# A change to a kernel

A Trainium2 kernel in raw Bass. Each change is traced through the code before it is run; then its result is given, and at the end why.

## The inputs

From the reference program:

~~~python
kernel_name = 'mk_prb_d1_jaxref_r4_5a2ba7'
_drawn_inputs = setup_inputs
def setup_inputs(seed: int=0):
    np.random.seed(seed)
    _w = jnp.asarray
    def _L0_attn_setup():
        import jax, jax.numpy as jnp
        import numpy as np
        DIM = 512
        N_HEADS = 16
        KV_RANK = 128
        NOPE = 128
        ROPE = 64
        VDIM = 128
        QK_HEAD = NOPE + ROPE
        THETA = 10000.0
        EPS = 1e-06
        SCALE = QK_HEAD ** (-0.5)
        NEG_INF = -1e+30
        def precompute_freqs(seq_len, head_dim, theta=THETA):
            freqs = 1.0 / theta ** (np.arange(0, head_dim, 2, dtype=np.float32) / head_dim)
            ang = np.outer(np.arange(seq_len, dtype=np.float32), freqs)
            return (jnp.asarray(np.cos(ang)), jnp.asarray(np.sin(ang)))
        def apply_rope(x, cos, sin):
            x2 = x.reshape(*x.shape[:-1], -1, 2)
            x0, x1 = (x2[..., 0], x2[..., 1])
            c = cos[None, :, None, :]
            s = sin[None, :, None, :]
            r0 = x0 * c - x1 * s
            r1 = x0 * s + x1 * c
            return jnp.stack([r0, r1], axis=-1).reshape(x.shape)
        def rmsnorm(x, w, eps=EPS):
            rms = jnp.sqrt(jnp.mean(x * x, axis=-1, keepdims=True) + eps)
            return x / rms * w
        key = jax.random.key(seed)
        ks = jax.random.split(key, 5)
        B, S = (2, 512)
        sc = lambda n: 1.0 / np.sqrt(n)
        return {'x': jax.random.normal(ks[0], (B, S, DIM), jnp.float32), 'wq': jax.random.normal(ks[1], (N_HEADS * QK_HEAD, DIM), jnp.float32) * sc(DIM), 'wkv_a': jax.random.normal(ks[2], (KV_RANK + ROPE, DIM), jnp.float32) * sc(DIM), 'wkv_b': jax.random.normal(ks[3], (N_HEADS * (NOPE + VDIM), KV_RANK), jnp.float32) * sc(KV_RANK), 'wo': jax.random.normal(ks[4], (DIM, N_HEADS * VDIM), jnp.float32) * sc(N_HEADS * VDIM), 'kv_norm_w': jnp.ones((KV_RANK,), jnp.float32)}
    _L0_attn_in = _L0_attn_setup()
    def _L0_ffn_setup():
        import jax, jax.numpy as jnp
        import numpy as np
        B, S, D_IN, D_OUT = (4, 512, 512, 512)
        EPS = 1e-10
        key = jax.random.key(seed)
        kx, kw, kb = jax.random.split(key, 3)
        x = jax.random.normal(kx, (B, S, D_IN), dtype=jnp.float32)
        weight = jax.random.normal(kw, (D_OUT, D_IN), dtype=jnp.float32) * 0.02
        bias = jax.random.normal(kb, (D_OUT,), dtype=jnp.float32) * 0.02
        return {'x': x, 'weight': weight, 'bias': bias}
    _L0_ffn_in = _L0_ffn_setup()
    _d = {'L0_attn_x': _L0_attn_in['x'], 'L0_attn_wq': _L0_attn_in['wq'], 'L0_attn_wkv_a': _L0_attn_in['wkv_a'], 'L0_attn_wkv_b': _L0_attn_in['wkv_b'], 'L0_attn_wo': _L0_attn_in['wo'], 'L0_attn_kv_norm_w': _L0_attn_in['kv_norm_w'], 'L0_ffn_weight': _L0_ffn_in['weight'], 'L0_ffn_bias': _L0_ffn_in['bias']}
    _x0 = _d['L0_attn_x']
    _d['L0_attn_x'] = jax.random.normal(jax.random.fold_in(jax.random.key(seed), 1), (1, 2048, 512), dtype=_x0.dtype)
    del _x0
    return _d
def setup_inputs(seed=0):
    import zlib
    import numpy as np
    out = dict(_drawn_inputs(seed))
    spreads = {'L0_attn_kv_norm_w': (1.0, 0.2)}
    factors = {'L0_ffn_bias': 3.017}
    for name, (base, spread) in spreads.items():
        noise = np.random.default_rng([zlib.crc32(name.encode()), seed]).standard_normal(out[name].shape)
        drawn = base * np.exp(spread * noise) if base else spread * noise
        out[name] = jnp.asarray(drawn.astype(out[name].dtype))
    for name, factor in factors.items():
        out[name] = (out[name] * factor).astype(out[name].dtype)
    return out
~~~

## The kernel

This version passes the check below. Parts that the changes do not touch are left out, as marked.

~~~python
from contextlib import ExitStack
import numpy as np
import concourse.bass as bass
from concourse import mybir
ALU = mybir.AluOpType
ACT = mybir.ActivationFunctionType
AXX = mybir.AxisListType.X
F32 = mybir.dt.float32
F32R = mybir.dt.float32r
BF16 = mybir.dt.bfloat16
ENG = mybir.EngineType
P = 128
S = 2048
D = 512
H = 16
NOPE = 128
ROPE = 64
HALF = ROPE // 2
RANK = 128
VDIM = 128
QK = NOPE + ROPE
IT = D // P
CW = 512
NCH = S // CW
QB = CW // P
NT = S // P
SCALE = float(QK) ** -0.5
MASKED = -1.0e30
# ... lines 29 to 35 stand in the diff
    if isinstance(value, int) and value <= 0:
        return
    eng.wait_ge(sem, value)
def heads_before(pos):
    j, m, p = pos
    return H * j + 2 * m + p
def tiles_before(pos):
    j, m, p = pos
    return QB * H * (j * (j + 1) // 2) + QB * (j + 1) * (2 * m + p)
def rows_before(pos):
    return QB * heads_before(pos)
def pairs_before(pos):
    j, m, p = pos
    return (H // 2) * j + m
def tiles_of(pos):
    return QB * (pos[0] + 1)
def first_of_chunk(pos):
    return isinstance(pos[1], int) and pos[1:] == (0, 0)
def first_row(pos, k):
    return max(0, k - QB * pos[0])
# ... lines 56 to 62 stand in the diff
        step((j, m + 1, 0), (j, m, 1), (j, m + 1, 1))
    for j in range(NCH):
        step((j, 0, 0), (j - 1, H // 2 - 1, 1) if j else None, (j, 0, 1))
        if j == 0:
            two_steps(0, 0)
        with nc.Fori(0 if j else 1, H // 2 - 1, engines=[engine]) as m:
            two_steps(j, m)
        step((j, H // 2 - 1, 1), (j, H // 2 - 1, 0), (j + 1, 0, 0) if j + 1 < NCH else None)
    step(None, (NCH - 1, H // 2 - 1, 1), None)
def build_prepare(nc, t, keep, stored):
    with ExitStack() as ctx:
        def sb(name, shape, dt=F32):
            return ctx.enter_context(nc.sbuf_tensor(name, shape, dt))
        def ps(name, shape):
            return ctx.enter_context(nc.psum_tensor(name, shape, F32))
        def sem(name):
            return ctx.enter_context(nc.semaphore(name))
        ident, xT, residual = keep["ident"], keep["xT"], keep["acc0"]
        Wq, Wp, Wv = keep["Wq"], keep["Wp"], keep["Wv"]
        w_ffn = sb("w_ffn", [P, IT, D])
        ffnT_h = sb("ffnT_h", [P, IT, D], F32R)
        ffnT_l = sb("ffnT_l", [P, IT, D], F32R)
        w_kva = sb("w_kva", [96, 2, D])
        kvaT_h = sb("kvaT_h", [P, IT, 192], F32R)
        kvaT_l = sb("kvaT_l", [P, IT, 192], F32R)
        rows = sb("rows", [1, D + RANK])
        ones = sb("ones", [P, P])
        bias_all = sb("bias_all", [P, D])
        norm_all = sb("norm_all", [P, RANK])
        wsum = sb("wsum", [P, 8])
        minus_half = sb("minus_half", [P, QB])
        x_in = sb("x_in", [P, QB, D])
        xhat = sb("xhat", [P, QB, D])
        xb = sb("xb", [P, QB, D])
        stats = sb("stats", [P, QB, 6])
        moments = sb("moments", [P, QB, 2])
        var_eps = sb("var_eps", [P, QB])
        rstd = sb("rstd", [P, QB])
# ... lines 101 to 111 left out
        wqn = [sb(f"wqn{i}", [P, D]) for i in range(2)]
        wqn_h = [sb(f"wqn_h{i}", [P, D], F32R) for i in range(2)]
        wqn_l = [sb(f"wqn_l{i}", [P, D], F32R) for i in range(2)]
        wqp = sb("wqp", [P, D])
        wqp_h = sb("wqp_h", [P, D], F32R)
        wqp_l = sb("wqp_l", [P, D], F32R)
# ... lines 118 to 122 left out
        woT_h = sb("woT_h", [P, D], F32R)
        woT_l = sb("woT_l", [P, D], F32R)
        w_flat = w_ffn[:, :, :].rearrange("p a i -> p (a i)")
        w_pos = residual[:, :, :].rearrange("p a i -> p (a i)")
        w_neg = xb[:, :, :].rearrange("p a i -> p (a i)")
# ... lines 128 to 130 left out
        pF = [ps(f"pF{i}", [P, D]) for i in range(2)]
# ... lines 132 to 136 left out
        s_w = sem("s_w")
        s_ones = sem("s_ones")
        s_bcast = sem("s_bcast")
        s_bcast_out = sem("s_bcast_out")
        s_abs = sem("s_abs")
        s_total = sem("s_total")
        s_thr = sem("s_thr")
        s_tern = sem("s_tern")
# ... lines 145 to 150 left out
        s_x = sem("s_x")
        s_stats = sem("s_stats")
        s_moments = sem("s_moments")
        s_var = sem("s_var")
        s_rstd = sem("s_rstd")
        s_xhat = sem("s_xhat")
        s_xb = sem("s_xb")
        s_xT = sem("s_xT")
# ... lines 159 to 205 left out
        def _(sp):
# ... lines 207 to 212 left out
            sp.dma_start(x_in[:, :, :], x_chunks[NCH - 1]).then_inc(s_x, 16)
# ... lines 214 to 219 left out
            sp.dma_start(keep["cosT"][:, :], t["cosT"][0]).then_inc(s_tables, 16)
            sp.dma_start(keep["sinT"][:, :], t["sinT"][0]).then_inc(s_tables, 16)
            def round_(c, first, more):
                d = c * -1 + (NCH - 1)
                for k in range(QB):
                    n, h = QB * c + k, c * -QB + (H - 1 - k)
                    if more or k < 2:
# ... lines 227 to 230 left out
                    if k == 0 and more:
                        sp.wait_ge(s_xhat, QB * (c + 1))
                        sp.wait_ge(s_xb, QB * (c + 1))
                        sp.dma_start(x_in[:, :, :], x_chunks[d - 1]).then_inc(s_x, 16)
                    if k == 1 and more:
# ... lines 236 to 246 left out
                    if k == 2 and more:
# ... lines 248 to 251 left out
        def _(pool):
            def low_parts(c, k):
# ... lines 254 to 256 left out
                pool.tensor_tensor(wkb_l[i][:, :, :], wkb[i][:, :, :], wkb_h[i][:, :, :].bitcast(F32),
                                   ALU.subtract).then_inc(s_low, 1)
                pool.wait_ge(s_high, 3 * n + 2)
                pool.wait_ge(s_low, 3 * n + 1)
                pool.tensor_tensor(wqp_l[half, :], wqp[half, :], wqp_h[half, :].bitcast(F32),
                                   ALU.subtract).then_inc(s_low, 1)
                pool.wait_ge(s_high, 3 * n + 3)
                pool.wait_ge(s_low, 3 * n + 2)
                pool.tensor_tensor(wqn_l[i][:, :], wqn[i][:, :], wqn_h[i][:, :].bitcast(F32),
                                   ALU.subtract).then_inc(s_low, 1)
            def norm(c):
                need(pool, s_var, c + 1)
                pool.tensor_tensor(rstd[:, :], var_eps[:, :], minus_half[:, :], ALU.pow).then_inc(s_rstd, 1)
            def add_bias(c):
                need(pool, s_acc, QB * c)
                pool.wait_ge(s_x, 16 * (c + 1))
                for b in range(QB):
                    pool.tensor_tensor(xb[:, b, :], x_in[:, b, :], bias_all[:, :], ALU.add).then_inc(s_xb, 1)
            def rotary_key(c, b):
                n = QB * c + b
                pool.wait_ge(s_ms, n + 1)
                pool.tensor_tensor(rrms[:, b:b + 1], ms[:, b:b + 1], minus_half[:, b:b + 1],
                                   ALU.pow).then_inc(s_rrms, 1)
                pool.wait_ge(s_rot, n + 1)
                need(pool, s_kpe_h, QB * c)
                pool.tensor_tensor(roped[:, b, 0:HALF], by_cos[:, b, 0:HALF], by_sin[:, b, HALF:], ALU.subtract)
                pool.tensor_tensor(roped[:, b, HALF:], by_cos[:, b, HALF:], by_sin[:, b, 0:HALF],
                                   ALU.add).then_inc(s_roped, 1)
            def low_keys(c, b):
                n = QB * c + b
                pool.wait_ge(s_kpe_h, n + 1)
                pool.tensor_tensor(kpe[:, b, 1, :], roped[:, b, :], kpe[:, b, 0, :].bitcast(F32),
                                   ALU.subtract).then_inc(s_kpe_l, 1)
                pool.wait_ge(s_vh, n + 1)
                pool.tensor_tensor(at(keep["V_l"], c, b, RANK), lat[:, b, :], at(keep["V_h"], c, b, RANK).bitcast(F32),
                                   ALU.subtract)
            pool.memset(minus_half[:, :], -0.5).then_inc(s_ones, 1)
            pool.wait_ge(s_ones, 2)
            low_parts(0, 0)
            norm(0)
            def round_(c, first, more):
                for s in range(4 * QB):
                    if s in (4, 5, 7, 9):
# ... lines 300 to 306 stand in the diff
                    if s == 11 and more:
                        norm(c + 1)
                    if s == 12 and more:
                        add_bias(c + 1)
                    if s % 4 == 2 and (more or s < 12):
                        low_parts(c, s // 4 + 1)
            rounds(ENG.Pool, round_)
        @block.scalar
        def _(act):
            def high_parts(c, k):
                n, i = QB * c + k, k % 2
                half = slice(ROPE * i, ROPE * (i + 1))
                act.wait_ge(s_load[i], 64 * (2 * c + k // 2 + 1))
                need(act, s_v, n - 1)
                act.activation(wkb_h[i][:, :, :], wkb[i][:, :, :], ACT.Copy).then_inc(s_high, 1)
                act.activation(wqp_h[half, :], wqp[half, :], ACT.Copy).then_inc(s_high, 1)
                act.activation(wqn_h[i][:, :], wqn[i][:, :], ACT.Copy).then_inc(s_high, 1)
            def weights(c, k, part):
                n, i = QB * c + k, k % 2
                if part == 0:
                    act.wait_ge(s_woT, n + 1)
                    need(act, s_v, n)
                    act.activation(woT_h[:, :], pW[0][:, :], ACT.Copy).then_inc(s_woT_h, 1)
                elif part == 1:
# ... lines 331 to 335 left out
                elif part == 2:
# ... lines 337 to 343 left out
            def x_high(c, b):
                if b == 0:
                    need(act, s_xT_out, 16 * c)
                act.wait_ge(s_xT, QB * c + b + 1)
                act.activation(xT[:, 0, :, b * P:(b + 1) * P], pX[b % 2][:, :, :], ACT.Copy).then_inc(s_xT_h, 1)
            def square(c, b):
# ... lines 350 to 352 left out
                act.activation(squares[:, :], pKV[b % 2][:, 0:RANK], ACT.Square,
                               accum_out=sumsq[:, b:b + 1]).then_inc(s_sumsq, 1)
# ... lines 355 to 361 left out
            def high_keys_transposed(c, b):
                act.wait_ge(s_kT, QB * c + b + 1)
                keys = pF[1 - b % 2]
                act.activation(at(keep["Kn_h"], c, b, P), keys[:, 0:P], ACT.Copy)
                act.activation(at(keep["Kp"], c, b, P), keys[:, P:2 * P], ACT.Copy).then_inc(s_kT_h, 1)
            act.dma_start(rows[:, 0:D], t["b_ffn"].rearrange("(a n) -> a n", a=1)).then_inc(s_const, 16)
            act.dma_start(rows[:, D:], t["kv_norm_w"].rearrange("(a n) -> a n", a=1)).then_inc(s_const, 16)
            act.dma_start(keep["order_f32"][:, :], t["order"]).then_inc(s_const, 16)
            act.dma_start(keep["mask_f32"][:, :], t["mask"]).then_inc(s_const, 16)
            act.dma_start(w_ffn[:, :, :], t["w_ffn"].rearrange("(a p) i -> p a i", p=P)).then_inc(s_w, 16)
            act.wait_ge(s_const, 16 * 6)
            act.activation(keep["mask"][:, :], keep["mask_f32"][:, :], ACT.Copy)
            act.activation(keep["ident16"][:, :], ident[:, :], ACT.Copy)
            act.activation(order[:, :], keep["order_f32"][:, :], ACT.Copy).then_inc(s_order, 1)
            act.wait_ge(s_aT, 1)
            act.activation(kvaT_h[:, :, 0:96], pX[0][:, :, 0:96], ACT.Copy).then_inc(s_aT_h, 1)
            act.wait_ge(s_aT, 2)
            act.activation(kvaT_h[:, :, 96:128], pX[1][:, :, 0:32], ACT.Copy).then_inc(s_aT_h, 1)
            for x in range(2):
# ... lines 381 to 386 stand in the diff
            def round_(c, first, more):
                for s in range(4 * QB):
                    if s < 4:
                        x_high(c, s)
                    if s in (4, 5, 7, 9):
                        square(c, (4, 5, 7, 9).index(s))
                    if first and s in LINEAR_SLOTS:
                        for it in LINEAR_SLOTS[s]:
                            high_linear(it)
                    if s in (6, 8, 10, 11):
                        high_keys(c, (6, 8, 10, 11).index(s))
                    if s >= 12:
                        high_keys_transposed(c, s - 12)
                    weights(c, s // 4, s % 4)
                    if s % 4 == 1 and (more or s < 12):
                        high_parts(c, s // 4 + 1)
# ... lines 403 to 424 stand in the diff
                dve.tensor_tensor(xT[:, 1, :, cols], pX[b % 2][:, :, :], xT[:, 0, :, cols].bitcast(F32),
                                  ALU.subtract).then_inc(s_xT_l, 1)
            def linear(c, b):
                dve.wait_ge(s_ffn, QB * c + b + 1)
                dve.wait_ge(s_xb, QB * c + b + 1)
                if b == 0:
                    need(dve, s_acc_out, 16 * c)
                dve.tensor_tensor(residual[:, b, :], pF[b % 2][:, :], xb[:, b, :], ALU.add).then_inc(s_acc, 1)
            def rotary_key(c, b):
                n = QB * c + b
                rotary = pKV[b % 2][:, RANK:RANK + ROPE]
                dve.wait_ge(s_sumsq, n + 1)
                need(dve, s_roped, QB * c)
                dve.tensor_tensor(by_cos[:, b, :], rotary, at(cosN, c, b, ROPE), ALU.mult)
                dve.tensor_tensor(by_sin[:, b, :], rotary, at(sinN, c, b, ROPE), ALU.mult).then_inc(s_rot, 1)
                need(dve, s_rrms, QB * c)
                dve.tensor_scalar(ms[:, b:b + 1], sumsq[:, b:b + 1], 1.0 / RANK, RMS_EPS,
                                  ALU.mult, ALU.add).then_inc(s_ms, 1)
            def latent_row(c, b):
                dve.wait_ge(s_rrms, QB * c + b + 1)
                need(dve, s_kT, QB * c)
                dve.scalar_tensor_tensor(out=lat[:, b, :], in0=pKV[b % 2][:, 0:RANK], scalar=rrms[:, b:b + 1],
                                         in1=norm_all[:, :], op0=ALU.mult, op1=ALU.mult).then_inc(s_lat, 1)
            def low_keys_transposed(c, b):
                dve.wait_ge(s_kT_h, QB * c + b + 1)
                dve.tensor_tensor(at(keep["Kn_l"], c, b, P), pF[1 - b % 2][:, 0:P], at(keep["Kn_h"], c, b, P).bitcast(F32),
                                  ALU.subtract).then_inc(s_kT_l, 1)
            def weights(c, k, part):
                n, i = QB * c + k, k % 2
                if part == 0:
                    dve.wait_ge(s_woT_h, n + 1)
                    dve.tensor_tensor(woT_l[:, :], pW[0][:, :], woT_h[:, :].bitcast(F32),
                                      ALU.subtract).then_inc(s_woT_l, 1)
                elif part == 1:
                    dve.wait_ge(s_pe_h, n + 1)
                    dve.tensor_copy(Wp[:, 1, :, ROPE * (1 - i):ROPE * (2 - i)], pP[:, 1, :, :]).then_inc(s_pe_l, 1)
                elif part == 2:
                    dve.wait_ge(s_q_h, n + 1)
                    dve.tensor_tensor(Wq[1 - i][:, 1, :, :], pQ, Wq[1 - i][:, 0, :, :].bitcast(F32),
                                      ALU.subtract).then_inc(s_q_l, 1)
                else:
                    dve.wait_ge(s_v_h, n + 1)
                    dve.tensor_tensor(Wv[1 - i][:, 1, :], pW[1][:, :], Wv[1 - i][:, 0, :].bitcast(F32),
                                      ALU.subtract).then_inc(s_v_l, 1)
            dve.memset(ones[:, :], 1.0).then_inc(s_ones, 1)
# ... lines 470 to 476 stand in the diff
                              ALU.subtract)
            for x in range(2):
                cols = slice(128 + HALF * x, 128 + HALF * (x + 1))
# ... lines 480 to 508 stand in the diff
                dve.tensor_tensor(ffnT_l[:, it, :], pF[it % 2][:, :], ffnT_h[:, it, :].bitcast(F32),
                                  ALU.subtract).then_inc(s_wT_l, 1)
            def round_(c, first, more):
                for s in range(4 * QB):
                    if s < 4:
                        x_low(c, s)
                    if s == 4 and first:
                        dve.wait_ge(s_tables, 64)
                    if s in (5, 7, 9):
                        latent_row(c, (5, 7, 9).index(s))
                    if s in (4, 5, 7, 9):
                        rotary_key(c, (4, 5, 7, 9).index(s))
                    if first and s in LINEAR_SLOTS:
                        for it in LINEAR_SLOTS[s]:
                            low_linear(it)
                    if s in (8, 9, 10, 11):
# ... lines 525 to 539 stand in the diff
            def transpose_x(c, b):
                n = QB * c + b
                pe.wait_ge(s_xhat, n + 1)
                if b >= 2:
                    pe.wait_ge(s_xT_l, n - 1)
                for it in range(IT):
                    mm = pe.transpose(pX[b % 2][:, it, :], xhat[:, b, it * P:(it + 1) * P], ident[:, :])
                mm.then_inc(s_xT, 1)
            def product(out, b, w_h, w_l, done):
                cols = slice(b * P, (b + 1) * P)
                for it in range(IT):
                    for k, (x, w) in enumerate(((0, w_h), (0, w_l), (1, w_h))):
                        mm = pe.matmul(out, xT[:, x, it, cols], w[:, it, :], start=(it == 0 and k == 0),
                                       stop=(it == IT - 1 and k == 2))
                mm.then_inc(done, 1)
            def latent(c, b):
                n = QB * c + b
                pe.wait_ge(s_xT_l, n + 1)
                need(pe, s_lat, n - 1)
                product(pKV[b % 2][:, 0:192], b, kvaT_h, kvaT_l, s_kv)
            def linear(c, b):
                if b >= 2:
                    pe.wait_ge(s_acc, QB * c + b - 1)
                elif b == 0:
                    need(pe, s_kT_l, QB * c)
                product(pF[b % 2][:, :], b, ffnT_h, ffnT_l, s_ffn)
            def transpose_keys(c, b):
# ... lines 567 to 571 left out
                keys = pF[1 - b % 2]
# ... lines 573 to 577 left out
            def weights(c, k, part):
# ... lines 579 to 585 left out
                elif part == 1:
# ... lines 587 to 592 left out
                                           start=True, stop=True)
                    mm.then_inc(s_pe, 1)
                elif part == 2:
                    pe.wait_ge(s_low, 3 * n + 3)
                    pe.wait_ge(s_woT_l, n + 1)
                    for it in range(IT):
                        cols = slice(it * P, (it + 1) * P)
                        for x, (a, b) in enumerate(((wqn_h, wkb_h), (wqn_h, wkb_l), (wqn_l, wkb_h))):
                            mm = pe.matmul(pQ[:, it, :], a[i][:, cols], b[i][:, 0, :], start=(x == 0), stop=(x == 2))
                    mm.then_inc(s_q, 1)
                else:
                    pe.wait_ge(s_pe_l, n + 1)
                    for x, (a, b) in enumerate(((wkb_h, woT_h), (wkb_h, woT_l), (wkb_l, woT_h))):
                        mm = pe.matmul(pW[1][:, :], a[i][:, 1, :], b[:, :], start=(x == 0), stop=(x == 2))
                    mm.then_inc(s_v, 1)
            pe.wait_ge(s_ones, 2)
            pe.wait_ge(s_const, 16 * 6)
            pe.matmul(pKV[0][:, :], ones[0:1, :], rows[:, 0:D], start=True, stop=True).then_inc(s_bcast, 1)
            pe.matmul(pKV[1][:, 0:RANK], ones[0:1, :], rows[:, D:], start=True, stop=True).then_inc(s_bcast, 1)
            for a in range(2):
# ... lines 613 to 624 stand in the diff
                                      ident[:, :])
                mm.then_inc(s_wT, 1)
            def round_(c, first, more):
                for s in range(4 * QB):
                    if s < 4:
# ... lines 630 to 638 stand in the diff
                    if first and s == 8:
                        pe.wait_ge(s_wT_l, IT)
                    if s in (8, 9, 10, 11):
                        linear(c, s - 8)
                    if s >= 12:
                        transpose_keys(c, s - 12)
                    weights(c, s // 4, s % 4)
            rounds(ENG.PE, round_)
def build_attention(nc, t, keep, stored):
    with ExitStack() as ctx:
        def sb(name, shape, dt=F32):
            return ctx.enter_context(nc.sbuf_tensor(name, shape, dt))
        def ps(name, shape=(P, 512)):
            return ctx.enter_context(nc.psum_tensor(name, list(shape), F32))
        def sem(name):
            return ctx.enter_context(nc.semaphore(name))
        xT, Wq, Wp, Wv = (keep[k] for k in ("xT", "Wq", "Wp", "Wv"))
        cosT = [keep["cosT"], sb("cosT1", [P, CW])]
        sinT = [keep["sinT"], sb("sinT1", [P, CW])]
        acc = [keep["acc0"], sb("acc1", [P, QB, D])]
# ... lines 659 to 667 left out
        rot_cos = sb("rot_cos", [P, CW])
# ... lines 669 to 681 left out
        p_rot = ps("p_rot")
        p_result = p_tr + [p_out]
        xT_in = sem("xT_in")
        tables_in = sem("tables_in")
# ... lines 686 to 689 left out
        rot_projected = sem("rot_projected")
# ... lines 691 to 697 left out
        rot_read = sem("rot_read")
# ... lines 699 to 708 left out
        rot_added = sem("rot_added")
# ... lines 710 to 713 left out
        def _(sp):
            def load_rotary(pos):
                sp.wait_ge(rot_projected, pairs_before(pos))
# ... lines 717 to 723 left out
            def load_chunk(j):
                sp.wait_ge(lat_projected, H * j)
                sp.wait_ge(rot_projected, H // 2 * j)
                sp.dma_start(xT[:, :, :, :].bitcast(F32), t["xT_scr"][j]).then_inc(xT_in, 16)
            def load_tables(j):
                need(sp, rot_read, H // 2 * (j - 1))
                need(sp, result_out, 16 * (j - 1))
                sp.dma_start(cosT[j % 2][:, :], t["cosT"][j]).then_inc(tables_in, 16)
                sp.dma_start(sinT[j % 2][:, :], t["sinT"][j]).then_inc(tables_in, 16)
                sp.dma_start(acc[j % 2][:, :, :], t["acc_scr"][j]).then_inc(tables_in, 16)
# ... lines 734 to 767 left out
        def _(pe):
            def project_rotary(pos):
                need(pe, wp_in, 16 * pairs_before(pos))
                if first_of_chunk(pos):
                    need(pe, xT_in, 16 * pos[0])
                need(pe, rot_read, pairs_before(pos))
                for it in range(IT):
                    mm = product(p_rot[:, :], Wp, it)
                mm.then_inc(rot_projected, 1)
            def project_latent(pos, it):
                g, p = heads_before(pos), pos[2]
                if it == 0:
                    need(pe, wq_in[p], 16 * pairs_before(pos))
# ... lines 781 to 817 left out
            def values(pos, k):
# ... lines 819 to 822 left out
                last = k == tiles_of(pos) - 1
                for a, (v, pt) in enumerate(((V_h, pT_h), (V_h, pT_l), (V_l, pT_h))):
                    mm = pe.matmul(p_out[:, cols], v[:, k, :], pt[r][:, cols], start=(k == 0 and a == 0),
                                   stop=(last and a == 2))
                mm.then_inc(pv_done, 1)
            def project_out(pos, i):
                g, p = heads_before(pos), pos[2]
                if i == 0:
                    pe.wait_ge(o_split, g + 1)
                    need(pe, wv_in[p], 16 * pairs_before(pos))
# ... lines 833 to 836 left out
            def step(cur, prev, nxt):
                units = tiles_of(cur) if cur else tiles_of(prev)
                tiles = tiles_of(prev) if prev else 0
                done = 0
                for u in range(units):
                    if cur:
                        scores(cur, u)
# ... lines 844 to 848 left out
                    if nxt and u == rotary_unit(nxt, units):
                        project_rotary(nxt)
                tail = list(range(done, tiles))
                for it in range(max(IT, len(tail))):
                    if nxt and it < IT:
                        project_latent(nxt, it)
# ... lines 855 to 860 left out
            for it in range(IT):
                project_latent((0, 0, 0), it)
            walk(nc, ENG.PE, step)
        @block.vector
        def _(dve):
            def copy_scores(pos, u):
                j, p = pos[0], pos[2]
                i, b = u // (j + 1), u % (j + 1)
                width = P * (i + 1) if b == j else CW
                n = tiles_before(pos) + u
                dve.wait_ge(scored, n + 1)
                dve.tensor_scalar(probs[p][:, i, b * CW:b * CW + width], p_score[u % 2][:, 0:width], SCALE, LOWEST,
                                  ALU.mult, ALU.max, accum_out=part_max[p][:, i, b:b + 1]).then_inc(copied, 1)
                if b == j:
                    dve.wait_ge(copied, n + 1)
                    need(dve, exped, rows_before(pos) - QB)
                    dve.tensor_reduce(neg_max[p][:, i:i + 1], part_max[p][:, i, 0:j + 1], AXX, ALU.max,
                                      negate=True).then_inc(maxed, 1)
            def split_tile(pos, k):
                r, cols = k % PT_RING, slice(first_row(pos, k) * P, CW)
# ... lines 881 to 896 stand in the diff
                dve.tensor_tensor(q_l[p][:, :], p_lat[:, :], q_h[p][:, :].bitcast(F32), ALU.subtract).then_inc(q_split, 1)
            def split_output(pos):
                dve.wait_ge(o_high, heads_before(pos) + 1)
                dve.tensor_tensor(o_l[:, :], p_out[:, :], o_h[:, :].bitcast(F32), ALU.subtract).then_inc(o_split, 1)
            def accumulate(pos):
                g, p = heads_before(pos), pos[2]
                a = acc[pos[0] % 2]
                dve.wait_ge(exped, rows_before(pos) + QB)
                need(dve, accumulated, QB * g)
                dve.reciprocal(inv_sum[p][:, :], row_sum[p][:, :]).then_inc(inverted, 1)
                dve.wait_ge(inverted, g + 1)
                for i in range(QB):
                    dve.wait_ge(out_projected, QB * g + i + 1)
                    dve.scalar_tensor_tensor(out=a[:, i, :], in0=p_result[i][:, :],
                                             scalar=inv_sum[p][:, i:i + 1], in1=a[:, i, :],
                                             op0=ALU.mult, op1=ALU.add).then_inc(accumulated, 1)
            def step(cur, prev, nxt):
                units = tiles_of(cur) if cur else tiles_of(prev)
                tiles = tiles_of(prev) if prev else 0
                for u in range(units):
                    if cur:
# ... lines 918 to 932 stand in the diff
        def _(act):
            def exp_row(pos, i):
                p, width = pos[2], P * (QB * pos[0] + i + 1)
                act.wait_ge(maxed, rows_before(pos) + i + 1)
                need(act, inverted, heads_before(pos) - 1)
                act.activation(probs[p][:, i, 0:width], probs[p][:, i, 0:width], ACT.Exp,
                               bias=neg_max[p][:, i:i + 1], scale=1.0,
                               accum_out=row_sum[p][:, i:i + 1]).then_inc(exped, 1)
            def high_tile(pos, k):
                r, cols, n = k % PT_RING, slice(first_row(pos, k) * P, CW), tiles_before(pos)
                act.wait_ge(transposed, n + k + 1)
                need(act, pv_done, n + k - PT_RING + 1 if k >= PT_RING else n)
                act.activation(pT_h[r][:, cols], p_tr[r][:, cols], ACT.Copy).then_inc(pT_high, 1)
            def high_output(pos):
                g = heads_before(pos)
                act.wait_ge(pv_done, tiles_before(pos) + tiles_of(pos))
                need(act, out_projected, QB * g)
                act.activation(o_h[:, :], p_out[:, :], ACT.Copy).then_inc(o_high, 1)
            def high_query(pos):
                act.wait_ge(lat_projected, heads_before(pos) + 1)
                free_query(pos)
                act.activation(q_h[pos[2]][:, :], p_lat[:, :], ACT.Copy).then_inc(q_high, 1)
            def high_rotary(pos):
                p = pos[2]
                act.wait_ge(rot_added, pairs_before(pos) + 1)
                free_query(pos)
                for half in (slice(0, ROPE), slice(ROPE, P)):
                    last = act.activation(qp_h[p][half, :], rotated[ROPE * p:ROPE * (p + 1), :], ACT.Copy)
                last.then_inc(qp_high, 1)
            def free_query(pos):
                j, m, p = pos
                if first_of_chunk(pos):
                    need(act, scored, tiles_before((j - 1, H // 2 - 1, 1)) if j else 0)
                else:
                    need(act, scored, tiles_before((j, m, 0)) if p else tiles_before((j, m - 1, 1)))
            def step(cur, prev, nxt):
                units = tiles_of(cur) if cur else tiles_of(prev)
                tiles = tiles_of(prev) if prev else 0
# ... lines 971 to 984 stand in the diff
            high_query((0, 0, 0))
            walk(nc, ENG.Activation, step)
        @block.gpsimd
        def _(pool):
            def add_rotary(pos):
                pool.wait_ge(rot_read, pairs_before(pos) + 1)
                need(pool, qp_ready, 2 * heads_before(pos))
                pool.tensor_tensor(rotated[:, :], rot_cos[:, :], rot_sin[:, :], ALU.add).then_inc(rot_added, 1)
            def low_rotary(pos):
                p = pos[2]
                own = slice(ROPE * p, ROPE * (p + 1))
                pool.wait_ge(qp_high, heads_before(pos) + 1)
                if p:
                    pool.wait_ge(qp_ready, 2 * heads_before(pos))
                else:
                    pool.wait_ge(rot_added, pairs_before(pos) + 1)
                pool.tensor_tensor(qp_l[p][0:ROPE, :], rotated[own, :], qp_h[p][own, :].bitcast(F32),
                                   ALU.subtract).then_inc(qp_ready, 1)
                pool.wait_ge(qp_ready, 2 * heads_before(pos) + 1)
                pool.tensor_tensor(qp_l[p][ROPE:P, :], rotated[own, :], qp_h[p][own, :].bitcast(F32),
                                   ALU.subtract).then_inc(qp_ready, 1)
            def step(cur, prev, nxt):
                if nxt and nxt[2] == 0:
                    add_rotary(nxt)
                if nxt:
                    low_rotary(nxt)
# ... lines 1011 to 1013 left out
def build(nc, t):
    with ExitStack() as ctx:
        def sb(name, shape, dt=F32):
            return ctx.enter_context(nc.sbuf_tensor(name, shape, dt))
        keep = {
# ... lines 1019 to 1029 left out
            "acc0": sb("acc0", [P, QB, D]),
            "cosT": sb("cosT_sb", [P, CW]),
# ... lines 1032 to 1034 left out
            "Wv": [sb(f"Wv{i}", [P, 2, D], F32R) for i in range(2)],
# ... lines 1036 to 1041 left out
def constants():
# ... lines 1043 to 1048 left out
    for x in range(2):
        for f in range(HALF):
            order[:, 2 * f + x, HALF * x + f] = 1.0
    return {
        "ident": np.eye(P, dtype=np.float32),
        "mask": np.where(np.tril(np.ones((P, P), bool)), 0.0, MASKED).astype(np.float32),
# ... lines 1055 to 1057 left out
        "cosT": by_chunk(np.concatenate([cos] * 4, 1)),
# ... lines 1059 to 1062 left out
def kernel(**inputs):
# ... lines 1064 to 1066 left out
    arrays["x"] = arrays["x"].reshape(S, D)
# ... lines 1068 to 1073 left out
    t["out"] = nc.dram_tensor("out_0", (S, D), F32, kind="ExternalOutput").ap()
    for name, shape, dt in (("xT_scr", (NCH, P, 2, IT, CW), F32), ("acc_scr", (NCH, P, QB, D), F32),
                            ("wq_scr", (H, P, 2, IT, P), F32), ("wp_scr", (H // 2, P, 2, IT, P), F32), ("wv_scr", (H, P, 2, D), F32)):
# ... lines 1077 to 1079 left out
    return r.results[0]["out_0"].reshape(1, S, D)
~~~

## The check

Each version is built for the chip and then run in the instruction-level simulator with its race detector on. The run must end, and the outputs must be finite and agree with the reference within bounds. A version can fail by a data race, a semaphore race, a deadlock, NaN or inf, wrong values, a read of memory that it has not written, or a refusal by the build. The simulator fills memory that was never written with NaN and refuses most reads of bytes that still belong to an earlier tile. The race detector takes semaphore waits and drains, with what follows from them, as order. Queue order serves between TensorE's matmuls and transposes, except in the row-tile case below; on another engine it does not order a compute instruction's write after an earlier compute instruction's read, whatever the distance. It also counts as data races, when nothing orders them, two engines on one PSUM bank and 32-partition quadrant, reads included; two matmuls from different row tiles of one tiling mode into one bank and quadrant; and two Pool instructions in which different Q7 cores both read or both write the same 16 partitions, the cores being counted from each operand's start partition. A wait on an engine's compute instruction covers its earlier compute instructions. Most reads of SBUF or PSUM bytes last written under another tensor's name are refused, padding included.

## Change 1, to the kernel above

~~~diff
--- before.py
+++ after.py
@@ -29,7 +29,7 @@
 LN_EPS = 1e-5
 RMS_EPS = 1e-6
 FFN_EPS = 1e-10
-LINEAR_SLOTS = {5: (0,), 6: (1,), 7: (2, 3)}
+LINEAR_SLOTS = {4: (0,), 5: (1,), 6: (2,), 7: (3,)}
 LOWEST = -3.0e38
 PT_RING = 3
 def need(eng, sem, value):
@@ -56,7 +56,7 @@
 def rotary_unit(nxt, units):
     if nxt[2]:
         return None
-    return units * 3 // 4 if first_of_chunk(nxt) else units // 2
+    return units * 3 // 4 if first_of_chunk(nxt) else units // 2 - 1
 def walk(nc, engine, step):
     def two_steps(j, m):
         step((j, m, 1), (j, m, 0), (j, m + 1, 0))
@@ -300,7 +300,7 @@
                         rotary_key(c, (4, 5, 7, 9).index(s))
                     if s == 5 and first:
                         pool.wait_ge(s_bcast_out, 2)
-                        pool.wait_ge(s_tern, 4)
+                        pool.wait_ge(s_tern, 3)
                         add_bias(0)
                     if s in (6, 8, 10, 11):
                         low_keys(c, (6, 8, 10, 11).index(s))
@@ -381,6 +381,8 @@
                 act.activation(kvaT_h[:, :, 128 + HALF * x:128 + HALF * (x + 1)], pX[1][:, :, 32 + x:96:2],
                                ACT.Copy).then_inc(s_aT_h, 1)
             high_parts(0, 0)
+            act.wait_ge(s_w, 16)
+            act.activation(w_pos, w_flat, ACT.Abs, accum_out=wsum[:, 0:1]).then_inc(s_abs, 1)
             def high_linear(it):
                 act.wait_ge(s_wT, it + 1)
                 act.activation(ffnT_h[:, it, :], pF[it % 2][:, :], ACT.Copy).then_inc(s_wT_h, 1)
@@ -403,22 +405,23 @@
             rounds(ENG.Activation, round_)
         @block.vector
         def _(dve):
-            def normalise(c):
-                dve.wait_ge(s_x, 16 * (c + 1))
-                for b in range(QB):
-                    dve.bn_stats(stats[:, b, :], x_in[:, b, :]).then_inc(s_stats, 4)
+            def block_stats(c, b):
+                if b == 0:
+                    dve.wait_ge(s_x, 16 * (c + 1))
+                dve.bn_stats(stats[:, b, :], x_in[:, b, :]).then_inc(s_stats, 4)
+            def moments_of_x(c):
                 dve.wait_ge(s_ones, 2)
                 dve.wait_ge(s_stats, 16 * (c + 1))
                 for b in range(QB):
                     dve.bn_aggr(moments[:, b, :], stats[:, b, :]).then_inc(s_moments, 1)
                 dve.wait_ge(s_moments, QB * (c + 1))
                 dve.tensor_scalar(var_eps[:, :], moments[:, :, 1], LN_EPS, None, ALU.add).then_inc(s_var, 1)
-            def scale_x(c):
-                dve.wait_ge(s_rstd, c + 1)
-                need(dve, s_xT, QB * c)
-                for b in range(QB):
-                    dve.tensor_scalar(xhat[:, b, :], x_in[:, b, :], moments[:, b, 0:1], rstd[:, b:b + 1],
-                                      ALU.subtract, ALU.mult).then_inc(s_xhat, 1)
+            def scale_x(c, b):
+                if b == 0:
+                    dve.wait_ge(s_rstd, c + 1)
+                    need(dve, s_xT, QB * c)
+                dve.tensor_scalar(xhat[:, b, :], x_in[:, b, :], moments[:, b, 0:1], rstd[:, b:b + 1],
+                                  ALU.subtract, ALU.mult).then_inc(s_xhat, 1)
             def x_low(c, b):
                 cols = slice(b * P, (b + 1) * P)
                 dve.wait_ge(s_xT_h, QB * c + b + 1)
@@ -470,7 +473,9 @@
             dve.wait_ge(s_bcast, 2)
             dve.tensor_copy(bias_all[:, :], pKV[0][:, :]).then_inc(s_bcast_out, 1)
             dve.tensor_copy(norm_all[:, :], pKV[1][:, 0:RANK]).then_inc(s_bcast_out, 1)
-            normalise(0)
+            for b in range(QB):
+                block_stats(0, b)
+            moments_of_x(0)
             dve.wait_ge(s_aT_h, 4)
             dve.tensor_tensor(kvaT_l[:, :, 0:96], pX[0][:, :, 0:96], kvaT_h[:, :, 0:96].bitcast(F32), ALU.subtract)
             dve.tensor_tensor(kvaT_l[:, :, 96:128], pX[1][:, :, 0:32], kvaT_h[:, :, 96:128].bitcast(F32),
@@ -480,29 +485,28 @@
                 kva_low = dve.tensor_tensor(kvaT_l[:, :, cols], pX[1][:, :, 32 + x:96:2],
                                             kvaT_h[:, :, cols].bitcast(F32), ALU.subtract)
             kva_low.then_inc(s_aT_l, 1)
-            scale_x(0)
+            for b in range(QB):
+                scale_x(0, b)
             def quantise(s):
                 if s == 0:
-                    dve.wait_ge(s_w, 16)
-                    dve.tensor_reduce(wsum[:, 0:1], w_flat, AXX, ALU.add, apply_absolute_value=True).then_inc(s_abs, 1)
-                elif s == 1:
                     dve.wait_ge(s_total, 1)
                     dve.tensor_scalar(wsum[:, 1:2], pF[1][:, 0:1], 1.0 / (D * D), None, ALU.mult).then_inc(s_thr, 1)
-                    dve.wait_ge(s_thr, 1)
+                    dve.tensor_scalar(wsum[:, 3:4], pF[1][:, 0:1], -1.0 / (D * D), None, ALU.mult).then_inc(s_thr, 1)
+                    dve.wait_ge(s_thr, 2)
                     dve.tensor_scalar(wsum[:, 2:3], wsum[:, 1:2], FFN_EPS, 0.5, ALU.add, ALU.mult).then_inc(s_thr, 1)
                     dve.tensor_scalar(wsum[:, 4:5], wsum[:, 1:2], FFN_EPS, -0.5, ALU.add, ALU.mult).then_inc(s_thr, 1)
-                    dve.wait_ge(s_thr, 3)
+                    dve.wait_ge(s_thr, 4)
                     dve.tensor_scalar(w_pos, w_flat, wsum[:, 2:3], None, ALU.is_gt).then_inc(s_tern, 1)
+                elif s == 1:
+                    dve.wait_ge(s_tern, 1)
+                    dve.scalar_tensor_tensor(out=w_neg, in0=w_flat, scalar=wsum[:, 4:5], in1=w_pos,
+                                             op0=ALU.is_lt, op1=ALU.subtract).then_inc(s_tern, 1)
                 elif s == 2:
-                    dve.tensor_scalar(w_neg, w_flat, wsum[:, 4:5], None, ALU.is_lt).then_inc(s_tern, 1)
                     dve.wait_ge(s_tern, 2)
-                    dve.tensor_tensor(w_neg, w_pos, w_neg, ALU.subtract).then_inc(s_tern, 1)
+                    dve.scalar_tensor_tensor(out=w_pos, in0=w_neg, scalar=wsum[:, 3:4], in1=w_flat,
+                                             op0=ALU.mult, op1=ALU.subtract).then_inc(s_tern, 1)
                 elif s == 3:
                     dve.wait_ge(s_tern, 3)
-                    dve.scalar_tensor_tensor(out=w_pos, in0=w_neg, scalar=wsum[:, 1:2], in1=w_flat,
-                                             op0=ALU.mult, op1=ALU.subtract).then_inc(s_tern, 1)
-                elif s == 4:
-                    dve.wait_ge(s_tern, 4)
                     dve.tensor_tensor(w_pos, w_pos, w_flat, ALU.add).then_inc(s_tern, 1)
             def low_linear(it):
                 dve.wait_ge(s_wT_h, it + 1)
@@ -525,15 +529,17 @@
                         linear(c, s - 8)
                     if s == 10:
                         latent_row(c, 3)
-                    if s == 11 and more:
-                        normalise(c + 1)
+                    if more and s in (4, 5, 6, 7):
+                        block_stats(c + 1, s - 4)
+                    if more and s == 8:
+                        moments_of_x(c + 1)
                     if s >= 12:
                         low_keys_transposed(c, s - 12)
                     weights(c, s // 4, s % 4)
                     if first:
                         quantise(s)
-                    if s == 12 and more:
-                        scale_x(c + 1)
+                    if more and s >= 12:
+                        scale_x(c + 1, s - 12)
             rounds(ENG.DVE, round_)
         @block.tensor
         def _(pe):
@@ -613,12 +619,14 @@
                 for it in range(IT):
                     mm = pe.transpose(pX[a][:, it, 0:96], w_kva[:, a, it * P:(it + 1) * P], ident[0:96, 0:96])
                 mm.then_inc(s_aT, 1)
+            pe.wait_ge(s_abs, 1)
+            pe.matmul(pF[1][:, 0:1], ones[:, :], wsum[:, 0:1], start=True, stop=True).then_inc(s_total, 1)
             pe.wait_ge(s_aT_l, 1)
             pe.wait_ge(s_bcast_out, 2)
             pe.wait_ge(s_order, 1)
             def transpose_linear(it):
                 if it == 0:
-                    pe.wait_ge(s_tern, 5)
+                    pe.wait_ge(s_tern, 4)
                 need(pe, s_wT_l, it - 1)
                 for a in range(IT):
                     mm = pe.transpose(pF[it % 2][:, a * P:(a + 1) * P], w_ste[:, a, it * P:(it + 1) * P],
@@ -630,9 +638,6 @@
                         transpose_x(c, s)
                     if s in (4, 5, 7, 9):
                         latent(c, (4, 5, 7, 9).index(s))
-                    if first and s == 1:
-                        pe.wait_ge(s_abs, 1)
-                        pe.matmul(pF[1][:, 0:1], ones[:, :], wsum[:, 0:1], start=True, stop=True).then_inc(s_total, 1)
                     if first and s in LINEAR_SLOTS:
                         for it in LINEAR_SLOTS[s]:
                             transpose_linear(it)
@@ -881,16 +886,19 @@
                 dve.wait_ge(pT_high, tiles_before(pos) + k + 1)
                 dve.tensor_tensor(pT_l[r][:, cols], p_tr[r][:, cols], pT_h[r][:, cols].bitcast(F32),
                                   ALU.subtract).then_inc(pT_split, 1)
-            def rotate(pos):
-                if first_of_chunk(pos):
-                    need(dve, tables_in, 48 * pos[0])
-                dve.wait_ge(rot_projected, pairs_before(pos) + 1)
-                need(dve, rot_added, pairs_before(pos))
-                dve.tensor_tensor(rot_cos[:, :], p_rot[:, :], cosT[pos[0] % 2][:, :], ALU.mult)
-                for q in range(P // HALF):
+            def rotate(pos, op):
+                if op == 0:
+                    if first_of_chunk(pos):
+                        need(dve, tables_in, 48 * pos[0])
+                    dve.wait_ge(rot_projected, pairs_before(pos) + 1)
+                    need(dve, rot_added, pairs_before(pos))
+                    dve.tensor_tensor(rot_cos[:, :], p_rot[:, :], cosT[pos[0] % 2][:, :], ALU.mult)
+                else:
+                    q = op - 1
                     to, of = slice(HALF * q, HALF * (q + 1)), slice(HALF * (q ^ 1), HALF * ((q ^ 1) + 1))
                     last = dve.tensor_tensor(rot_sin[to, :], p_rot[of, :], sinT[pos[0] % 2][of, :], ALU.mult)
-                last.then_inc(rot_read, 1)
+                    if op == 4:
+                        last.then_inc(rot_read, 1)
             def split_query(pos):
                 p = pos[2]
                 dve.wait_ge(q_high, heads_before(pos) + 1)
@@ -918,15 +926,17 @@
                         copy_scores(cur, u)
                     if u < tiles:
                         split_tile(prev, u)
-                    if nxt and u == rotary_unit(nxt, units):
-                        rotate(nxt)
+                    for op in range(5):
+                        if nxt and nxt[2] == 0 and u == min(rotary_unit(nxt, units) + op // 2, units - 1):
+                            rotate(nxt, op)
                 if prev:
                     split_output(prev)
                 if nxt:
                     split_query(nxt)
                 if prev:
                     accumulate(prev)
-            rotate((0, 0, 0))
+            for op in range(5):
+                rotate((0, 0, 0), op)
             split_query((0, 0, 0))
             walk(nc, ENG.DVE, step)
         @block.scalar
@@ -971,14 +981,16 @@
                 for u in range(units):
                     if u < tiles:
                         high_tile(prev, u)
-                    if cur and (u + 1) % (cur[0] + 1) == 0:
+                    if cur and (u + 1) % (cur[0] + 1) == 0 and u + 1 < units:
                         exp_row(cur, u // (cur[0] + 1))
                     if cur and cur[2] == 0 and u == 1:
                         high_rotary(nxt)
+                if nxt and nxt[2] == 0:
+                    high_rotary(nxt)
                 if prev:
                     high_output(prev)
-                if nxt and nxt[2] == 0:
-                    high_rotary(nxt)
+                if cur:
+                    exp_row(cur, QB - 1)
                 if nxt:
                     high_query(nxt)
             high_rotary((0, 0, 0))
~~~

### Trace

1. The hunks in order.
 - `LINEAR_SLOTS` goes to `{4: (0,), 5: (1,), 6: (2,), 7: (3,)}` on PE, ACT and DVE; banks pF[0], pF[1].
 - `rotary_unit` returns `units // 2 - 1` for ordinary pairs; p_rot.
 - Pool slot 5 waits `s_tern` 3 instead of 4 before `add_bias(0)`; xb, x_in.
 - ACT gains `ACT.Abs` from w_flat to w_pos with its sum in wsum[:, 0:1]; s_w, s_abs.
 - `normalise` splits into `block_stats(c, b)` and `moments_of_x(c)`, and `scale_x` becomes one block per call; x_in, stats, moments, var_eps, xhat.
 - The start of DVE calls the new forms for chunk 0.
 - `quantise` takes four slots and adds wsum[:, 3:4]; s_thr, s_tern.
 - The DVE round calls `block_stats(c + 1, s - 4)` in slots 4 to 7, `moments_of_x(c + 1)` in slot 8, and `scale_x(c + 1, s - 12)` from slot 12.
 - PE moves the pF[1][:, 0:1] matmul before the rounds, and waits `s_tern` 4 in `transpose_linear`.
 - Attention DVE spreads `rotate` over units, and ACT moves `high_rotary(nxt)` and the last `exp_row`.

2. LINEAR_SLOTS. Does PE at slot 4 wait on something DVE cannot yet give? `pe.wait_ge(s_tern, 4)` is met by `quantise(3)`, at the end of DVE slot 3, which needs PE only through `weights(0, 0, 3)` of slot 3. In slot 6, `need(pe, s_wT_l, 1)` is met by `low_linear(0)` of DVE slot 4; in slot 7, the wait for 2 is met by `low_linear(1)` of slot 5. These waits are consistent as long as DVE actually gets from slot 4 to slot 5, which step 6 tests.

3. Abs sum and total. w_pos is a view of acc0, and ACT's Abs is its first writer. The chain to DVE's later write is `s_abs` 1, PE matmul, `s_total` 1, `dve.wait_ge(s_total, 1)`, then `is_gt` into w_pos. That orders the WAW. The matmul reads `ones` after `s_ones` 2 and wsum column 0 after `s_abs`. DVE reads pF[1] after `s_total`, and the next PE write of pF[1] comes after `s_tern` 4. Closed by those waits. Abs with an accumulator output is an ordinary ACTIVATE form; SBUF source and destination are legal.

4. quantise arithmetic. s_thr goes 1 (column 1), 2 (column 3), wait 2, 3 (column 2), 4 (column 4), wait 4: the counts match. With t the ternary value, slot 1 gives w_neg = (w < -thr) - (w > thr) = -t. Slot 2 gives w_pos = (-t)(-mean) - w = t·mean - w, and slot 3 adds w. This is the former result. Waits `s_tern` 1, 2, 3 cover each read and the overwriting of w_pos. wsum[:, 3:4] is inside [P, 8] and written before its read, through `s_thr` 4.

5. Pool's lower count. w_neg views xb, which `add_bias(0)` overwrites. Its last reader is the slot 2 instruction, which raises s_tern to 3. `pool.wait_ge(s_tern, 3)` therefore covers it; the slot 3 add touches only w_pos and w_flat. Closed.

6. block_stats in slots 4 to 7. Can x_in hold chunk 1 at DVE slot 4 of round c = 0? `block_stats(1, 0)` begins with `dve.wait_ge(s_x, 16 * (c + 1))`, with its argument c = 1: s_x >= 32. The initial load gives 16. The second load is in SP's round at k == 0: `sp.wait_ge(s_xhat, QB * (c + 1))`, `sp.wait_ge(s_xb, QB * (c + 1))`, then the DMA into x_in with `s_x` +16.
 - s_xhat >= 4 is met by the four `scale_x(0, b)` before the rounds.
 - s_xb >= 4 needs all four blocks of `add_bias(0)`, whose only call is in Pool slot 5.

7. What must Pool pass before `add_bias(0)`? In Pool's round, the line `rotary_key(c, (4, 5, 7, 9).index(s))` stands before `if s == 5 and first:`. Slot 4 runs `rotary_key(0, 0)`: it waits s_ms 1 and s_rot 1, both produced by DVE's `rotary_key(0, 0)` in slot 4, which precedes `block_stats` in the DVE slot body. Slot 5 runs `rotary_key(0, 1)`: n = 1, so `pool.wait_ge(s_ms, 2)`.

8. Who raises s_ms to 2? Only `dve.tensor_scalar(ms[:, b:b + 1], ...).then_inc(s_ms, 1)` in DVE's `rotary_key(0, 1)`, called in DVE slot 5. DVE is at the end of slot 4, before `weights(0, 1, 0)`, in the wait for s_x 32. An engine's stream does not pass its own wait. The cycle is:
 - DVE slot 4 waits s_x 32, from SP's second load;
 - SP waits s_xb 4, from Pool's `add_bias(0)`;
 - Pool waits s_ms 2 in `rotary_key(0, 1)`, from DVE slot 5.

 Could left-out SP lines raise s_x another way? Every consumer counts 16 per chunk (`16 * (c + 1)`), with the initial load and one load per round shown. The diff does not touch SP. The previous `normalise(c + 1)` stood in slot 11, after DVE slot 5, so the cycle did not exist there. It is closed now, on every schedule.

9. Later rounds, briefly. For c >= 1, `add_bias(c)` ran at Pool slot 12 of the preceding round, so the load of chunk c + 1 does not hang on slot 5. Only round 0 has the cycle. The stats buffer: `moments_of_x(c + 1)` in slot 8 overwrites moments after `scale_x(c, 3)` has run in the preceding round; s_x at chunk c + 1 implies s_xhat 4(c + 1), which orders it.

10. Attention rotate. For j = 0, units = 4, unit 1 takes ops 0 and 1, unit 2 ops 2 and 3, unit 3 op 4; for j = 1, units 3, 4, 5. All five run once, and `rot_read` rises only at op 4, so PE's next write of p_rot waits for all reads. PE's `project_rotary` uses the same first unit.

11. ACT order in attention. `high_rotary(nxt)` waits rot_added, which needs DVE's loop; that loop needs ACT's `high_tile` calls, already issued. `exp_row(cur, 3)` waits maxed, raised in DVE's loop before `split_output`. DVE's `accumulate(prev)` needs only the previous head's exped. No cycle shows there. The PE lines that read probs are left out, so their exact wait is not seen.

12. Weighing. The hunks for the ternary weights and the attention order hold in the printed lines. The one certain fault is the early `block_stats(1, 0)`: in the first round DVE, SP and Pool wait on each other before any chunk of the preparation is finished. It is met first and does not depend on timing. The forecast is a deadlock.

Verdict before the run: it deadlocks (chance of passing: 3 in 100).

### Result

The version deadlocked.

~~~text
DeadlockException: Deadlock detected!
simulate(): machine quiescent with 34 timeline(s) still parked — deadlock:
  core 0 I-1227: parked on SemWait { wait: SyncWait { sync_type: semaphore, id: 123, ant_name: Some("s_x"), wait_mode: sem_ge_imm, wait_value: Some(32), wait_reg: None }, receive_overhead_ns: 11 }
  core 0 I-1757: parked on SemWait { wait: SyncWait { sync_type: semaphore, id: 155, ant_name: Some("s_woT_l"), wait_mode: sem_ge_imm, wait_value: Some(2), wait_reg: None }, receive_overhead_ns: 29 }
  core 0 I-408: parked on SemWait { wait: SyncWait { sync_type: semaphore, id: 135, ant_name: Some("s_ms"), wait_mode: sem_ge_imm, wait_value: Some(2), wait_reg: None }, receive_overhead_ns: 35 }
~~~

## Trying a fix

Step 8 found it: `s_x` 32 is DVE's wait in `block_stats(1, 0)`, `s_ms` 2 is Pool's in `rotary_key(0, 1)`. A repair needs `add_bias(0)` before that Pool wait; moving it to slot 4 keeps the early statistics.

~~~diff
--- before.py
+++ after.py
@@ -299,5 +299,5 @@
                     if s in (4, 5, 7, 9):
                         rotary_key(c, (4, 5, 7, 9).index(s))
-                    if s == 5 and first:
+                    if s == 4 and first:
                         pool.wait_ge(s_bcast_out, 2)
                         pool.wait_ge(s_tern, 3)
~~~

Pool's slot 4 needs only DVE's `rotary_key(0, 0)`, which precedes `block_stats(1, 0)`, and `s_tern` 3 from slot 2. `s_xb` then reaches 4, and SP can load chunk 1. The last reader of `w_neg` is still covered before `xb` is overwritten. The left-out SP lines ahead of that load likely wait only on head 0. The remaining risk is a second fault, hidden until now, in the attention order. Chance of passing: 77 in 100.

The patched version passed the check.

The pass confirms that the cycle is gone; the patched version was not run on a chip. The patch cures the ordering and keeps the change whole. It gives up only Pool's `rotary_key(0, 1)` running before `add_bias(0)`. "A repair needs" is too strong: later `block_stats` calls would also open this cycle. "needs only" omits `s_bcast_out` 2 and `s_x` 16. What the left-out SP lines wait on was a guess.

## Why change 1 failed

An engine's stream does not pass its own unmet wait, so a wait may not depend on work that stands later in the same stream; the message shows the rule at work. Before the change, `normalise(c + 1)` in slot 11 came after DVE's slot 5 and kept these lines safe. A chip would likely hang too (not run): the Trainium skill's page on debugging hangs names an unsatisfiable set of semaphore waits as a cause.

The trace in hindsight. The forecast was right for the right cause; steps 6 to 8 decided it and hold. Recounted: `s_thr` ends at 4, `s_tern` at 4, and for ordinary pairs `rotate` uses units 1, 2, 3 for j = 0 and 3, 4, 5 for j = 1. Step 10 left out the steps into a new chunk: there the `min` puts all five ops in unit 3 for j = 0, and uses units 6 and 7 for j = 1, still once each. Step 8 leaned on left-out SP lines not raising `s_x` otherwise, which the parked wait settles. Step 11 left the PE lines that read `probs` unseen; the patched version keeps the attention hunks, so the checker raises nothing there. Two uses of "only" were too strong. In step 2, DVE's slot 3 also needs PE through `x_low(0, 3)`, which waits by way of ACT on `transpose_x(0, 3)`; that stands before PE's slot 4, so the conclusion stays. In step 11, `accumulate(prev)` also waits for `out_projected`, which follows ACT's `high_output(prev)` by way of `o_split`; ACT issues that before `exp_row(cur, 3)`, so no cycle comes of it. No second fault was named, and none showed.

To carry over. When a load's consumer is moved to an earlier slot, follow the load's own buffer-free waits through every engine in each round, and above all in the first, where a special-case call such as `add_bias(0)` may sit later than in other rounds, and check that no link needs work that stands later in the waiting engine's own stream.
